# A change to a kernel

A Trainium2 kernel in raw Bass. Each change is traced through the code before it is run; then its result is given, and at the end why.

## The inputs

From the reference program:

~~~python
kernel_name = 'mk_conv_seq_d1_conv_nchw256_r4_8aa79f'
~~~

The reference program's inputs, by name, type and shape:

~~~text
x: float32 [16, 64, 16, 16]
L0_conv_norm1_g: float32 [64]
L0_conv_norm1_b: float32 [64]
L0_conv_in_w: float32 [192, 64]
L0_conv_in_b: float32 [192]
L0_conv_out_w: float32 [64, 64]
L0_conv_out_b: float32 [64]
L0_conv_proj_w: float32 [64, 64]
L0_conv_proj_b: float32 [64]
L0_conv_norm2_g: float32 [64]
L0_conv_norm2_b: float32 [64]
L0_conv_fc1_w: float32 [256, 64]
L0_conv_fc1_b: float32 [256]
L0_conv_fc2_w: float32 [64, 256]
L0_conv_fc2_b: float32 [64]
~~~

## The kernel

This version passes the check below. Parts that the changes do not touch are left out, as marked.

~~~python
from contextlib import ExitStack
import numpy as np
import concourse.bass as bass
from concourse import mybir
F32 = mybir.dt.float32
F32R = mybir.dt.float32r
ALU = mybir.AluOpType
ACT = mybir.ActivationFunctionType
AX = mybir.AxisListType
B, C, HH, WW = 16, 64, 16, 16
WIN, SHIFT = 8, 4
HEADS = 8
D = C // HEADS
HIDDEN = 4 * C
EPS = 1e-6
P = 128
TOK = HH * WW
TILES = B // 2
L = WIN * WIN
BLK = TOK // P
GRP = BLK * 2
SLOTS = 4
RG = SLOTS * D
M2 = HIDDEN // P
STEP = 2 * TOK
STEPS = TILES // 2
ALL = TILES * TOK
QB = 4
VB = 5
AHEAD = 3
NV = 10
B1, BQK, QS, BV, OUTB, PROJB, B2, FC2B, FC1B = 0, 1, 2, 3, 4, 5, 6, 7, 8
E_VEC = 0
E_SEL = E_VEC + NV
E_SPREAD = E_SEL + 8
E_ONES = E_SPREAD + 16
E_SLOT = E_ONES + 2
E_ROW = E_SLOT + SLOTS
E_G1 = E_ROW + 2
E_IN = E_G1 + 2
EARLY = E_IN + 3 * C
LATE = HIDDEN + M2 * C + 2 * P + C
def swin_block_kernel(nc, x_tok_d, x_ch_d, early_d, ident_d, late_d, out_d):
    ctx = ExitStack()
    with ctx:
        def sb(name, shape, dtype=F32):
            return ctx.enter_context(nc.sbuf_tensor(name, shape, dtype))
        def bank(name, n=1):
            return ctx.enter_context(nc.psum_tensor(name, [P, n, 512], F32))
        def sem(name):
            return ctx.enter_context(nc.semaphore(name))
# ... lines 52 to 81 left out
        minus_sel = sb("minus_sel", [P, 4, 2, L], F32R)
# ... lines 83 to 90 left out
        qk = sb("qk", [P, QB, 2, TOK])
# ... lines 92 to 96 left out
        probs = sb("probs", [P, 2, 1024])
# ... lines 98 to 112 left out
        ps_t = bank("ps_t", 2)
        ps_m = bank("ps_m", 2)
        ps_u = bank("ps_u")
        ps_o = bank("ps_o")
# ... lines 117 to 146 left out
        qk_projected = sem("qk_projected")
        v_projected = sem("v_projected")
        qk_first_copied = sem("qk_first_copied")
        qk_copied = sem("qk_copied")
        v_copied = sem("v_copied")
# ... lines 152 to 161 left out
        probs_done = sem("probs_done")
        values_weighed = sem("values_weighed")
        sums_transposed = sem("sums_transposed")
# ... lines 165 to 168 left out
        y_done = sem("y_done")
        y_squared = sem("y_squared")
# ... lines 171 to 175 left out
        y_rstd_wide = sem("y_rstd_wide")
        y_rstd_spread = sem("y_rstd_spread")
        z_done = sem("z_done")
        fc1_done = sem("fc1_done")
        gelu_done = sem("gelu_done")
# ... lines 181 to 184 left out
        XTOK = [(0, 1), (1, 2), (2, 4), (4, 8)]
        def xtok_load(k):
            return next(i for i, (a, b) in enumerate(XTOK) if a <= k < b)
        def tile_ok(k):
            return 0 <= k < TILES
        def tokens(k):
            return slice(k * TOK, (k + 1) * TOK)
        def score_bank(k, w):
            return ps_t if k == 0 and w == 1 else ps_s
        def store_parts(s):
            return [(0, STEP // 2), (STEP // 2, STEP)] if s == STEPS - 1 else [(0, STEP)]
        def spread_bank(k):
            if k < TILES - 3:
                return ps_m[:, 1, :]
            return (ps_m[:, 0, :], ps_o[:, 0, :], ps_o[:, 0, TOK:])[k - TILES + 3]
        def fc1_bank(s, m):
            return (ps_s, ps_t, ps_m)[(2 * s + m) % 3]
        def fc2_bank(s, a=0):
            return ps_o if s == 2 else ps_m if a else ps_u
        block = ctx.enter_context(nc.Block())
        @block.sync
        def _(sp):
            def mask_heads(k, dst, src, done, heads=SLOTS):
                b = k % QB
                sp.wait_ge(qk_copied, k + 1)
                if k < QB:
                    sp.wait_ge(masked_zeroed[k], 1)
                else:
                    sp.wait_ge(scores_shifted, 2 * (k - QB) + 2)
                for h in range(heads):
                    sp.dma_start(masked[dst + h:dst + C:SLOTS, b, h], qk[src + h:src + C:SLOTS, b]).then_inc(done, 16)
            for i, (a, b) in enumerate(XTOK[:2]):
                sp.dma_start(x_tok[:, a * TOK:b * TOK], x_tok_d[:, a * TOK:b * TOK]).then_inc(xtok_loaded[i], 16)
            mask_heads(0, C, 0, q_masked[0], 2)
            for k in range(1, TILES):
                mask_heads(k, 0, C, k_masked[k % QB], 2 if k in (1, 2) else SLOTS)
                mask_heads(k, C, 0, q_masked[k % QB])
            for s in range(STEPS):
# ... lines 223 to 228 left out
        def _(pe):
            def warm_up(products, ps=ps_t):
                for _ in range(products):
                    nc.tensor.matmul(ps[:, 0, 0:P], zeros[:], zeros[:], start=True, stop=True)
            def x_transpose(k):
                if k == 0:
                    pe.wait_ge(x_first_scaled, 1)
                    pe.wait_ge(ident_loaded, 16)
                else:
                    pe.wait_ge(x_scaled, k)
                if k >= 1:
                    pe.wait_ge(v_copied, 2 * k)
                for n in range(BLK):
                    ins = nc.tensor.transpose(ps_m[:, 0, n * P:(n + 1) * P],
                                              xhat[:, k % 2, n * P:(n + 1) * P], ident)
                ins.then_inc(x_transposed, 1)
            def project_qk(k):
                pe.wait_ge(xn_copied, k + 1)
                if k >= 2 * AHEAD + 1:
                    pe.wait_ge(z_done, k - 2 * AHEAD)
                for w in range(2):
                    r = slice(C * w, C * w + C)
                    for s in range(2):
                        ins = nc.tensor.matmul(ps_m[C * s:C * s + C, w, 0:TOK], w_qkv[r, C * s:C * s + C],
                                               xn[r, k % 2, :], start=True, stop=True, tile_position=(C * w, C * s))
                ins.then_inc(qk_projected, 1)
            def project_v(k):
                if k in (0, TILES - 1):
                    pe.wait_ge(qk_copied, k + 1)
                if k == TILES - 1:
                    pe.wait_ge(z_done, 2)
                for n in range(BLK):
                    for w in range(2):
                        r = slice(C * w, C * w + C)
                        for u in range(2):
                            t = slice((2 * n + u) * L, (2 * n + u + 1) * L)
                            ins = nc.tensor.matmul(ps_m[C * u:C * u + C, w, TOK + n * C:TOK + (n + 1) * C],
                                                   xn[r, k % 2, t], w_qkv[r, 2 * C:3 * C],
                                                   start=True, stop=True, tile_position=(C * w, C * u))
                ins.then_inc(v_projected, 1)
            def project_qkv(k):
                project_qk(k)
                project_v(k)
            def score_unit(ps, base, stationary, k, w, n, g, u):
                b = k % QB
                r = base + RG * g
                t = slice((2 * n + u) * L, (2 * n + u + 1) * L)
                return nc.tensor.matmul(ps[L * u:L * u + L, g, n * TOK:(n + 1) * TOK], qk[r:r + RG, b, w, t],
                                        masked[r:r + RG, b, :, w, t], start=(n == 0), stop=True,
                                        skip_group_check=True, tile_position=(r, L * u))
            def scores_ready(k, w):
                if k == 0:
                    pe.wait_ge(k_masked_dve, w + 1)
                    pe.wait_ge(k_masked_act, w + 1)
                elif w == 0:
                    pe.wait_ge(k_masked[k % QB], 64 * (k // QB) + (0, 32, 32, 64)[k % QB])
                if k in (1, 2) and w == 0:
                    pe.wait_ge(k_masked_dve, 2 + k)
                if k >= 1:
                    pe.wait_ge(max_found, 2 * k + w)
            def scores_t_ready(k, w):
                if w == 0:
                    pe.wait_ge(q_masked[k % QB], 64 * (k // QB) + (64 if k % QB else 32))
                if k == 0:
                    pe.wait_ge(q_masked_act, w + 1)
                if k + w == 0:
                    pe.wait_ge(max_found, 2)
                if k + w >= 1:
                    pe.wait_ge(probs_done, 2 * k + w)
            def scores(k, w):
                scores_ready(k, w)
                for n in range(BLK):
                    for g in range(2):
                        for u in range(2):
                            ins = score_unit(score_bank(k, w), 0, qk, k, w, n, g, u)
                ins.then_inc(scores_done, 1)
            def scores_both(k, w, j, v):
                scores_ready(k, w)
                scores_t_ready(j, v)
                for n in range(BLK):
                    for g in range(2):
                        for u in range(2):
                            ins = score_unit(ps_s, 0, qk, k, w, n, g, u)
                    if n == BLK - 1:
                        ins.then_inc(scores_done, 1)
                    for g in range(2):
                        for u in range(2):
                            score_unit(ps_t, C, qk, j, v, n, g, u)
            def scores_t(j, w):
                scores_t_ready(j, w)
                for n in range(BLK):
                    for g in range(2):
                        for u in range(2):
                            score_unit(ps_t, C, qk, j, w, n, g, u)
            def shift_scores(k, w):
                if w == 0:
                    pe.wait_ge(max_spread, k + 1)
                if k + w == 0:
                    pe.wait_ge(minus_sel_made, 1)
                for g in range(2):
                    ins = nc.tensor.matmul(ps_t[:, g, :], minus_sel[:, 2 * w + g].rearrange("q u j -> q (u j)"),
                                           max_x[:, k % 2, :], start=False, stop=True, skip_group_check=True)
                ins.then_inc(scores_shifted, 1)
            def weigh_values(k, w):
                pe.wait_ge(probs_done, 2 * k + w + 1)
                if w == 0:
                    pe.wait_ge(v_copied, 2 * k + 2)
                    if k >= 1:
                        pe.wait_ge(sums_transposed, k)
                    if k in (0, VB - 1):
                        pe.wait_ge(vz_set, 4 if k else 2)
                u5 = ps_u[:, 0, :].rearrange("q (w n e g i) -> q w n e g i", w=2, n=BLK, e=2, g=2)
                for g in range(2):
                    for n in range(BLK):
                        for h in range(SLOTS):
                            c = ((g * BLK + n) * SLOTS + h) * L
                            ins = nc.tensor.matmul(u5[32 * h:32 * h + 32, w, n, :, g, :],
                                                   vz[:, k % VB, w, n, SLOTS * g + h, :], probs[:, w, c:c + L],
                                                   start=True, stop=True, tile_position=(0, 32 * h))
                ins.then_inc(values_weighed, 1)
            def project_out(k):
                pe.wait_ge(attn_done, k + 1)
                if k == 0:
                    pe.wait_ge(late_weights_made, 6)
                    pe.wait_ge(w_fc1_made, 1)
                if k >= 1:
                    pe.wait_ge(y_var_done, k)
                o4 = ps_o[:, 0, 0:TOK].rearrange("q (n u i) -> q n u i", n=BLK, u=2)
                for u in range(2):
                    for j in range(4):
                        w, c = j // 2, 32 * (j % 2)
                        ins = nc.tensor.matmul(o4[32 * j:32 * j + 32, :, u, :], w_out[:, u, c:c + 32],
                                               attn[:, w * P:(w + 1) * P], start=True, stop=True, tile_position=(0, 32 * j))
                ins.then_inc(out_projected, 1)
            def y_sum(k):
                pe.wait_ge(y_done, k + 1)
                pe.wait_ge(y_squared, k + 1)
                for n in range(BLK):
                    for s in range(2):
                        for j in range(4):
                            c = n * P + 32 * j
                            src = y_sq[:, c:c + 32] if s else y_all[:, k * TOK + c:k * TOK + c + 32]
                            ins = nc.tensor.matmul(ps_o[32 * j:32 * j + 32, 0, 4 * n + 2 * s:4 * n + 2 * s + 2], src, ones2,
                                                   start=True, stop=True, tile_position=(0, 32 * j))
                ins.then_inc(y_summed, 1)
            def y_spread(k):
                pe.wait_ge(y_rstd_wide, k + 1)
                if k < TILES - 3:
                    pe.wait_ge(v_copied, 2 * min(k + 2 * AHEAD + 1, TILES - (k == 1)))
                    if k == 1:
                        pe.wait_ge(qk_copied, TILES)
                    if k >= 1:
                        pe.wait_ge(z_done, k)
                elif k == TILES - 2:
                    pe.wait_ge(y_var_done, TILES)
                for n in range(BLK):
                    ins = nc.tensor.transpose(spread_bank(k)[:, n * P:(n + 1) * P], rstd2_x[:, k % 2, n, :], ident)
                ins.then_inc(y_rstd_spread, 1)
            def fc1(s, m):
                i = 2 * s + m
                pe.wait_ge(z_done, max(2 * s + 2, TILES - 2 if i == 2 else 0))
                if i == 0:
                    pe.wait_ge(w_fc1_made, 1)
                if i == 1:
                    pe.wait_ge(probs_done, 2 * TILES)
                if i >= 3:
                    pe.wait_ge(gelu_done, i - 2)
                for w in range(2):
                    r = slice(C * w, C * w + C)
                    ins = nc.tensor.matmul(fc1_bank(s, m)[:, w, :], w_fc1[r, m * P:(m + 1) * P],
                                           z_all[r, s * STEP:(s + 1) * STEP],
                                           start=True, stop=True, tile_position=(C * w, 0))
                ins.then_inc(fc1_done, 1)
            def fc2(s):
                pe.wait_ge(gelu_done, 2 * s + 2)
                if s == 0:
                    pe.wait_ge(sums_transposed, TILES)
                if s == 1:
                    pe.wait_ge(result_done, 1)
                if s == STEPS - 1:
                    pe.wait_ge(result_done, 2)
                for a, b in store_parts(s):
                    for m in range(M2):
                        for w in range(2):
                            ins = nc.tensor.matmul(fc2_bank(s, a)[C * w:C * w + C, 0, a:b], w_fc2_t[:, m * C:(m + 1) * C],
                                                   hidden[:, s % 2, m, w, a:b], start=(m == 0), stop=(m == M2 - 1),
                                                   tile_position=(0, C * w), skip_group_check=True)
                    ins.then_inc(fc2_done, 1)
            def late_products_out():
                pe.wait_ge(late_loaded, 16)
                pe.wait_ge(b_qk_made, 1)
                nc.tensor.matmul(ps_o[:, 0, 0:C], out_w_x, proj_w_t, start=True, stop=True)
                for w in range(2):
                    nc.tensor.matmul(ps_o[C * w:C * w + C, 0, C:C + 1], proj_w_t, vec[0:C, OUTB:OUTB + 1],
                                     start=True, stop=True)
            def late_products_bias():
                for m in range(M2):
                    nc.tensor.matmul(ps_o[:, 0, C + 1 + m:C + 2 + m], w_fc1_t[0:C, m * P:(m + 1) * P],
                                     vec[0:C, B2:B2 + 1], start=True, stop=True)
                nc.tensor.matmul(ps_o[:, 0, C + 3:C + 4], w_v_x, vec[0:C, B1:B1 + 1],
                                 start=True, stop=True).then_inc(late_products_done, 1)
            def fc1_mean():
                pe.wait_ge(w_fc1_scaled, 1)
                pe.wait_ge(late_weights_made, 5)
                nc.tensor.matmul(ps_o[:, 0, TOK:2 * TOK], mean_w[:], w_fc1_s[:],
                                 start=True, stop=True).then_inc(w_fc1_mean_done, 1)
            def bias_of_v():
                pe.wait_ge(late_weights_made, 5)
                for w in range(2):
                    ins = nc.tensor.matmul(ps_o[C * w:C * w + C, 0, C + 4:C + 5], w_out[:, 0, :], b_v[:],
                                           start=True, stop=True)
                ins.then_inc(late_products_done, 1)
            def first_slot():
                scores_t(0, 0)
                x_transpose(2)
                shift_scores(0, 0)
                project_qkv(2)
                scores_both(1, 0, 0, 1)
                shift_scores(0, 1)
                x_transpose(3)
                weigh_values(0, 0)
                scores(1, 1)
                project_qkv(3)
                late_products_bias()
            def slot(t):
                more = tile_ok(t + 1)
                if more:
                    scores_both(t + 1, 0, t, 0)
                else:
                    scores_t(t, 0)
                if t == 1:
                    x_transpose(AHEAD + 1)
                shift_scores(t, 0)
                if t == 1:
                    weigh_values(0, 1)
                if t + AHEAD == TILES - 1:
                    project_qk(t + AHEAD)
                elif tile_ok(t + AHEAD):
                    project_qkv(t + AHEAD)
                elif t + AHEAD == TILES:
                    project_v(TILES - 1)
                if t >= 2:
                    weigh_values(t - 1, 1)
                    project_out(t - 2)
                if not more:
                    fc1(0, 0)
                if more:
                    scores_both(t + 1, 1, t, 1)
                else:
                    scores_t(t, 1)
                shift_scores(t, 1)
                if t == 1:
                    fc1_mean()
                    bias_of_v()
                if tile_ok(t + AHEAD + 1):
                    x_transpose(t + AHEAD + 1)
                if t >= AHEAD:
                    y_spread(t - AHEAD)
                weigh_values(t, 0)
                if t >= 2:
                    y_sum(t - 2)
            pe.wait_ge(zeros_set, 1)
            warm_up(8)
            pe.wait_ge(early_loaded, 16)
            nc.tensor.matmul(ps_o[:, 0, 0:1], w_in_t[0:C, 0:2 * C], vec[0:C, B1:B1 + 1],
                             start=True, stop=True).then_inc(bias_product_done, 1)
            warm_up(3)
            pe.wait_ge(mean_w_set, 1)
            pe.wait_ge(w_in_scaled, 1)
            nc.tensor.matmul(ps_u[:, 0, 0:3 * C], mean_w[:], w_scaled[:],
                             start=True, stop=True).then_inc(w_in_mean_done, 1)
            warm_up(1)
            x_transpose(0)
            warm_up(2)
            pe.wait_ge(w_qkv_made, 1)
            project_qk(0)
            late_products_out()
            warm_up(2)
            project_v(0)
            scores(0, 0)
            x_transpose(1)
            scores(0, 1)
            project_qkv(1)
            warm_up(2, ps_u)
            first_slot()
            for t in range(1, TILES):
                slot(t)
            weigh_values(TILES - 1, 1)
            project_out(TILES - 2)
            fc1(0, 1)
            y_spread(TILES - 3)
            y_sum(TILES - 2)
            fc1(1, 0)
            project_out(TILES - 1)
            fc1(1, 1)
            y_sum(TILES - 1)
            fc2(0)
            fc1(2, 0)
            fc1(2, 1)
            y_spread(TILES - 2)
            y_spread(TILES - 1)
            fc2(1)
            fc1(3, 0)
            fc1(3, 1)
            fc2(2)
            fc2(3)
        @block.vector
        def _(dve):
            def groups(ap):
                return ap.rearrange("q (n c) -> q n c", n=GRP)
            def ln1_stats(k):
                b = k % 2
                dve.wait_ge(xtok_loaded[xtok_load(k)], 16)
                if k >= 3:
                    dve.wait_ge(x_var_done, k - 2)
                for n in range(GRP):
                    c = k * TOK + n * C
                    nc.vector.bn_stats(stats1[:, b, n, :], x_tok[:, c:c + C]).then_inc(x_stats_done, 1)
                dve.wait_ge(x_stats_done, GRP * k + GRP)
                for n in range(GRP):
                    ins = nc.vector.bn_aggr(mv1[:, b, n, :], stats1[:, b, n, :])
                ins.then_inc(x_moments_done, 1)
            def ln1_var_first():
                dve.wait_ge(x_moments_done, 1)
                nc.vector.tensor_scalar(var1[:, 0, :], mv1[:, 0, :, 1], EPS, None, op0=ALU.add).then_inc(x_first_var_done, 1)
            def ln1_scale_first():
                dve.wait_ge(x_rstd_done, 1)
                nc.vector.tensor_tensor(groups(xhat[:, 0, :]), groups(x_tok[:, tokens(0)]),
                                        rstd1[:, 0, :].unsqueeze(2).to_broadcast([P, GRP, C]),
                                        op=ALU.mult).then_inc(x_first_scaled, 1)
            def find_max(k, w):
                dve.wait_ge(scores_done, 2 * k + w + 1)
                if k >= 1:
                    dve.wait_ge(max_transposed, k)
                nc.vector.tensor_reduce(row_max[:, 16 * w:16 * w + 16],
                                        score_bank(k, w)[:].rearrange("q g (h j) -> q (g h) j", j=L),
                                        axis=AX.X, op=ALU.max).then_inc(max_found, 1)
            def transpose_max(k):
                dve.wait_ge(max_found, 2 * k + 2)
                if k >= 1:
                    dve.wait_ge(max_spread, k)
                nc.vector.transpose(max_t[:], row_max[:]).then_inc(max_transposed, 1)
            def transpose_sums(k):
                dve.wait_ge(values_weighed, 2 * k + 2)
                if k >= 1:
                    dve.wait_ge(attn_scaled, k)
                nc.vector.transpose(sums[:].rearrange("q n r -> q (n r)"), ps_u[:, 0, :]).then_inc(sums_transposed, 1)
            def invert_sums(k):
                dve.wait_ge(sums_transposed, k + 1)
                nc.vector.reciprocal(recip[:], sums[:, :, 2 * D:2 * D + 2]).then_inc(recip_done, 1)
            def scale_attn(k):
                dve.wait_ge(recip_done, k + 1)
                if k >= 1:
                    dve.wait_ge(attn_done, k)
                nc.vector.tensor_tensor(attn_tok[:].rearrange("q n (u d) -> q n u d", u=2),
                                        sums[:, :, 0:2 * D].rearrange("q n (u d) -> q n u d", u=2),
                                        recip[:].unsqueeze(3).to_broadcast([P, 16, 2, D]),
                                        op=ALU.mult).then_inc(attn_scaled, 1)
            def transpose_attn(k):
                dve.wait_ge(attn_scaled, k + 1)
                if k >= 1:
                    dve.wait_ge(out_projected, k)
                nc.vector.transpose(attn[:], attn_tok[:].rearrange("q n e -> q (n e)")).then_inc(attn_done, 1)
            def residual(k):
                dve.wait_ge(out_projected, k + 1)
                if k == 0:
                    dve.wait_ge(xch_loaded, 16)
                    dve.wait_ge(late_weights_made, 6)
                nc.vector.scalar_tensor_tensor(y_all[:, tokens(k)], ps_o[:, 0, 0:TOK], b_out[:, 0:1], x_ch[:, tokens(k)],
                                               op0=ALU.add, op1=ALU.add).then_inc(y_done, 1)
            def ln2_var(k):
                o = ps_o[:, 0, 0:8].rearrange("q (n s w) -> q n s w", n=BLK, s=2)
                dve.wait_ge(y_summed, k + 1)
                if k >= TILES - 2:
                    dve.wait_ge(y_var_done, k)
                    nc.vector.tensor_copy(y_mean[:], o[:, :, 0, :]).then_inc(y_mean_done, 1)
                    dve.wait_ge(y_mean_done, k - TILES + 3)
                    nc.vector.tensor_tensor(y_msq[:], y_mean[:], y_mean[:], op=ALU.mult).then_inc(y_msq_done, 1)
                dve.wait_ge(y_msq_done, k + 1)
                if k >= 1:
                    dve.wait_ge(y_rstd_done, k)
                nc.vector.scalar_tensor_tensor(y_var[:], o[:, :, 1, :], EPS, y_msq[:],
                                               op0=ALU.add, op1=ALU.subtract).then_inc(y_var_done, 1)
            def ln2_scale(k):
                dve.wait_ge(y_rstd_spread, TILES if k == TILES - 2 else k + 1)
                nc.vector.tensor_tensor(z_all[:, tokens(k)], y_all[:, tokens(k)], spread_bank(k)[:, 0:TOK],
                                        op=ALU.mult).then_inc(z_done, 1)
            def mask_k_first(w):
                if w == 0:
                    dve.wait_ge(qk_first_copied, 1)
                else:
                    dve.wait_ge(qk_copied, 1)
                for h in range(3):
                    ins = nc.vector.tensor_scalar(masked[0:C, 0, h, w], qk[C:P, 0, w], slot_mask[C:P, h:h + 1], None,
                                                  op0=ALU.mult)
                ins.then_inc(k_masked_dve, 1)
            def late_weights():
                dve.wait_ge(late_products_done, 1)
                for u in range(2):
                    nc.vector.tensor_scalar(w_out[:, u, :], ps_o[:, 0, 0:C], row_mask[:, u:u + 1], None,
                                            op0=ALU.mult).then_inc(late_weights_made, 1)
                nc.vector.tensor_tensor(b_fc1[:], ps_o[:, 0, C + 1:C + 1 + M2], vec[:, FC1B:FC1B + M2],
                                        op=ALU.add).then_inc(late_weights_made, 1)
                nc.vector.tensor_tensor(b_out[:], ps_o[:, 0, C:C + 1], vec[:, PROJB:PROJB + 1],
                                        op=ALU.add).then_inc(late_weights_made, 1)
                nc.vector.tensor_tensor(b_v[:], ps_o[:, 0, C + 3:C + 4], vec[:, BV:BV + 1],
                                        op=ALU.add).then_inc(late_weights_made, 1)
            def late_bias():
                dve.wait_ge(late_weights_made, 5)
                dve.wait_ge(late_products_done, 2)
                nc.vector.tensor_tensor(b_out[:], b_out[:], ps_o[:, 0, C + 4:C + 5], op=ALU.add).then_inc(late_weights_made, 1)
                dve.wait_ge(w_fc1_mean_done, 1)
                dve.wait_ge(w_fc1_scaled, 1)
                nc.vector.tensor_tensor(w_fc1[:], w_fc1_s[:], ps_o[:, 0, TOK:2 * TOK],
                                        op=ALU.subtract).then_inc(w_fc1_made, 1)
            def set_ones(first, last):
                v = vz[:, first:last].rearrange("q b w n h e -> q (b w n h) e")
                for u in range(2):
                    nc.vector.memset(v[L * u:L * u + L, :, 2 * D + u:2 * D + u + 1], 1.0).then_inc(vz_set, 1)
            def spread_max_dve(k):
                dve.wait_ge(max_transposed, k + 1)
                nc.vector.tensor_tensor(max_x[:, k, :].rearrange("q (n i) -> q n i", n=16),
                                        max_t[:].unsqueeze(1).to_broadcast([P, 16, 32]),
                                        spread16.unsqueeze(2).to_broadcast([P, 16, 32]),
                                        op=ALU.mult).then_inc(max_spread, 1)
            def mask_k_half(k):
                dve.wait_ge(qk_copied, k + 1)
                dve.wait_ge(masked_zeroed[k], 1)
                for h in (2, 3):
                    ins = nc.vector.tensor_scalar(masked[0:C, k, h], qk[C:P, k], slot_mask[C:P, h:h + 1], None,
                                                  op0=ALU.mult)
                ins.then_inc(k_masked_dve, 1)
            def finish(s):
                dve.wait_ge(y_done, 2 * s + 2)
                if s >= 2:
                    dve.wait_ge(stored[s - 2], 16)
                for i, (a, b) in enumerate(store_parts(s)):
                    dve.wait_ge(fc2_done, s + 1 + i)
                    nc.vector.scalar_tensor_tensor(result[:, s % 2, a:b], fc2_bank(s, a)[:, 0, a:b], vec[:, FC2B:FC2B + 1],
                                                   y_all[:, s * STEP + a:s * STEP + b],
                                                   op0=ALU.add, op1=ALU.add).then_inc(result_done, 1)
            def slot(t):
                if tile_ok(t - AHEAD):
                    ln2_var(t - AHEAD)
                if tile_ok(t - AHEAD - 1):
                    ln2_scale(t - AHEAD - 1)
                if tile_ok(t + 1):
                    find_max(t + 1, 0)
                if t == 0:
                    mask_k_half(2)
                if t >= 1 and tile_ok(t + AHEAD + 2):
                    ln1_stats(t + AHEAD + 2)
                if tile_ok(t - 1):
                    transpose_sums(t - 1)
                if tile_ok(t - 2):
                    residual(t - 2)
                if tile_ok(t - 1):
                    invert_sums(t - 1)
                if tile_ok(t + 1):
                    find_max(t + 1, 1)
                    transpose_max(t + 1)
                if t == 0:
                    spread_max_dve(1)
                    late_weights()
                    dve.wait_ge(vz_zeroed, VB)
                    set_ones(VB - 1, VB)
                if tile_ok(t - 1):
                    scale_attn(t - 1)
                    transpose_attn(t - 1)
                if t == 1:
                    late_bias()
# ... lines 700 to 712 left out
            dve.wait_ge(w_in_scaled, 1)
            nc.vector.tensor_tensor(w_qkv[:], w_scaled[:], ps_u[:, 0, 0:3 * C], op=ALU.subtract).then_inc(w_qkv_made, 1)
            dve.wait_ge(bias_product_done, 1)
            nc.vector.tensor_scalar(b_qk[:], ps_o[:, 0, 0:1], vec[:, BQK:BQK + 1], vec[:, QS:QS + 1],
                                    op0=ALU.add, op1=ALU.mult).then_inc(b_qk_made, 1)
            ln1_stats(2)
# ... lines 719 to 723 left out
            transpose_max(0)
            spread_max_dve(0)
            mask_k_half(1)
            ln1_stats(4)
            ln1_stats(5)
            dve.wait_ge(vz_zeroed, VB - 1)
            set_ones(0, VB - 1)
            for t in range(TILES):
                slot(t)
            ln2_scale(TILES - 4)
            ln2_var(TILES - 3)
            transpose_sums(TILES - 1)
            invert_sums(TILES - 1)
            residual(TILES - 2)
            scale_attn(TILES - 1)
            ln2_scale(TILES - 3)
            transpose_attn(TILES - 1)
            ln2_var(TILES - 2)
            residual(TILES - 1)
            ln2_var(TILES - 1)
            finish(0)
            ln2_scale(TILES - 2)
            ln2_scale(TILES - 1)
            finish(1)
            finish(2)
            finish(3)
        @block.scalar
        def _(act):
            def copy_xn(k):
                act.wait_ge(x_transposed, k + 1)
                if k >= 2:
                    act.wait_ge(v_projected, k - 1)
                nc.scalar.activation(xn[:, k % 2, :], ps_m[:, 0, 0:TOK], ACT.Copy).then_inc(xn_copied, 1)
            def copy_qk(k):
                if k < TILES - 1:
                    act.wait_ge(v_projected, k + 1)
                else:
                    act.wait_ge(qk_projected, k + 1)
                if k >= QB:
                    act.wait_ge(scores_shifted, 2 * (k - QB) + 2)
                nc.scalar.activation(qk[:, k % QB], ps_m[:, :, 0:TOK], ACT.Identity,
                                     bias=b_qk[:, 0:1]).then_inc(qk_copied, 1)
            def copy_qk_first():
                act.wait_ge(qk_projected, 1)
                act.wait_ge(b_qk_made, 1)
                for w in range(2):
                    nc.scalar.activation(qk[:, 0, w], ps_m[:, w, 0:TOK], ACT.Identity,
                                         bias=b_qk[:, 0:1]).then_inc(qk_copied if w else qk_first_copied, 1)
            def copy_v(k):
                act.wait_ge(v_projected, k + 1)
                if k < VB:
                    act.wait_ge(vz_zeroed, k + 1)
                else:
                    act.wait_ge(values_weighed, 2 * (k - VB) + 2)
                for u in range(2):
                    r = slice(L * u, L * u + L)
                    nc.scalar.activation(
                        vz[r, k % VB, :, :, :, D * u:D * u + D].rearrange("q w n h d -> q w (n h) d"),
                        ps_m[r, :, TOK:TOK + P].rearrange("q w (m d) -> q w m d", d=D),
                        ACT.Copy).then_inc(v_copied, 1)
            def exponentiate(k, w):
                act.wait_ge(scores_shifted, 2 * k + w + 1)
                if k >= 1:
                    act.wait_ge(values_weighed, 2 * (k - 1) + w + 1)
                nc.scalar.activation(probs[:, w, :], ps_t[:].rearrange("q g c -> q (g c)"), ACT.Exp).then_inc(probs_done, 1)
            def square_y(k):
                act.wait_ge(y_done, k + 1)
                if k >= 1:
                    act.wait_ge(y_summed, k)
                nc.scalar.activation(y_sq[:], y_all[:, tokens(k)], ACT.Square).then_inc(y_squared, 1)
            def mask_k_first():
                act.wait_ge(qk_copied, 1)
                act.wait_ge(masked_zeroed[0], 1)
                for w in range(2):
                    nc.scalar.activation(masked[0:C, 0, 3, w], qk[C:P, 0, w], ACT.Copy,
                                         scale=slot_mask[C:P, 3:4]).then_inc(k_masked_act, 1)
            def mask_q_first(w):
                for h in (2, 3):
                    ins = nc.scalar.activation(masked[C:P, 0, h, w], qk[0:C, 0, w], ACT.Copy, scale=slot_mask[0:C, h:h + 1])
                ins.then_inc(q_masked_act, 1)
            def square_mean(k):
                act.wait_ge(y_summed, k + 1)
                if k >= 1:
                    act.wait_ge(y_var_done, k)
                nc.scalar.activation(y_msq[:], ps_o[:, 0, 0:8].rearrange("q (n s w) -> q n s w", n=BLK, s=2)[:, :, 0, :],
                                     ACT.Square).then_inc(y_msq_done, 1)
            def gelu(s, m):
                act.wait_ge(fc1_done, 2 * s + m + 1)
                if s == 0 and m == 0:
                    act.wait_ge(late_weights_made, 3)
                if s >= 2:
                    act.wait_ge(fc2_done, s - 1)
                nc.scalar.activation(hidden[:, s % 2, m], fc1_bank(s, m)[:], ACT.Gelu,
                                     bias=b_fc1[:, m:m + 1]).then_inc(gelu_done, 1)
            def slot(t):
                exponentiate(t, 0)
                if tile_ok(t + AHEAD):
                    copy_qk(t + AHEAD)
                if t + AHEAD < TILES - 1:
                    copy_v(t + AHEAD)
                if t + AHEAD == TILES:
                    copy_v(TILES - 1)
                if tile_ok(t - 2):
                    square_y(t - 2)
                exponentiate(t, 1)
                if tile_ok(t + AHEAD + 1):
                    copy_xn(t + AHEAD + 1)
                if tile_ok(t - 2):
                    square_mean(t - 2)
            act.dma_start(early[:], early_d).then_inc(early_loaded, 16)
            act.dma_start(ident_sb[:], ident_d).then_inc(ident_loaded, 16)
            for i, (a, b) in enumerate(XTOK[2:], 2):
                act.dma_start(x_tok[:, a * TOK:b * TOK], x_tok_d[:, a * TOK:b * TOK]).then_inc(xtok_loaded[i], 16)
                if i == 2:
                    act.dma_start(late[:], late_d).then_inc(late_loaded, 16)
            act.dma_start(x_ch[:], x_ch_d).then_inc(xch_loaded, 16)
            act.wait_ge(early_loaded, 16)
            nc.scalar.activation(minus_sel[:].rearrange("q a u j -> q (a u) j"), sel8.unsqueeze(2).to_broadcast([P, 8, L]),
                                 ACT.Copy).then_inc(minus_sel_made, 1)
            copy_xn(0)
            copy_qk_first()
            mask_k_first()
            copy_v(0)
            mask_q_first(0)
            copy_xn(1)
            mask_q_first(1)
            copy_qk(1)
            copy_v(1)
            act.wait_ge(late_loaded, 16)
            nc.scalar.activation(w_fc1_s[:], w_fc1_t, ACT.Copy, scale=g2).then_inc(w_fc1_scaled, 1)
            copy_xn(2)
# ... lines 855 to 874 left out
        def _(pool):
            def groups(ap):
                return ap.rearrange("q (n c) -> q n c", n=GRP)
            def ln1_rstd(k):
                b = k % 2
                if k == 0:
                    pool.wait_ge(x_first_var_done, 1)
                else:
                    pool.wait_ge(x_moments_done, k + 1)
                    nc.gpsimd.tensor_scalar(var1[:, b, :], mv1[:, b, :, 1], 1.0, EPS,
                                            op0=ALU.mult, op1=ALU.add).then_inc(x_var_done, 1)
                    pool.wait_ge(x_var_done, k)
                nc.gpsimd.tensor_tensor(rstd1[:, b, :], var1[:, b, :], minus_half[:], op=ALU.pow).then_inc(x_rstd_done, 1)
            def ln1_scale(k):
                b = k % 2
                pool.wait_ge(x_rstd_done, k + 1)
                if k >= 2:
                    pool.wait_ge(x_transposed, k - 1)
                nc.gpsimd.tensor_tensor(groups(xhat[:, b, :]), groups(x_tok[:, tokens(k)]),
                                        rstd1[:, b, :].unsqueeze(2).to_broadcast([P, GRP, C]),
                                        op=ALU.mult).then_inc(x_scaled, 1)
            def spread_max(k):
                pool.wait_ge(max_transposed, k + 1)
                if k >= 2:
                    pool.wait_ge(scores_shifted, 2 * (k - 2) + 2)
                nc.gpsimd.tensor_tensor(max_x[:, k % 2, :].rearrange("q (n i) -> q n i", n=16),
                                        max_t[:].unsqueeze(1).to_broadcast([P, 16, 32]),
                                        spread16.unsqueeze(2).to_broadcast([P, 16, 32]),
                                        op=ALU.mult).then_inc(max_spread, 1)
            def ln2_rstd(k):
                pool.wait_ge(y_var_done, k + 1)
                if k >= 1:
                    pool.wait_ge(y_rstd_wide, k)
                nc.gpsimd.tensor_tensor(rstd2[:].rearrange("q n w -> q (n w)"), y_var[:].rearrange("q n w -> q (n w)"),
                                        minus_half[:], op=ALU.pow).then_inc(y_rstd_done, 1)
            def ln2_widen(k):
                pool.wait_ge(y_rstd_done, k + 1)
                if k >= 2:
                    pool.wait_ge(y_rstd_spread, k - 1)
                nc.gpsimd.tensor_scalar(rstd2_x[:, k % 2].rearrange("q n (w c) -> q n w c", w=2),
                                        rstd2[:].unsqueeze(3).to_broadcast([P, BLK, 2, C]), 1.0, None,
                                        op0=ALU.mult).then_inc(y_rstd_wide, 1)
            def zero_values(b):
                nc.gpsimd.memset(vz[:, b].rearrange("q w n h e -> q (w n h e)"), 0.0).then_inc(vz_zeroed, 1)
            def slot(t):
                if tile_ok(t - AHEAD):
                    ln2_rstd(t - AHEAD)
                    ln2_widen(t - AHEAD)
                if tile_ok(t + AHEAD + 2):
                    ln1_rstd(t + AHEAD + 2)
                    ln1_scale(t + AHEAD + 2)
                if t >= 1 and tile_ok(t + 1):
                    spread_max(t + 1)
            def zero_masked(b):
                nc.gpsimd.memset(masked[:, b].rearrange("q h w t -> q (h w t)"), 0.0).then_inc(masked_zeroed[b], 1)
# ... lines 930 to 954 left out
def kernel(**inputs):
# ... lines 956 to 977 left out
    def twice(v):
        return np.concatenate([v, v], 0)
# ... lines 980 to 992 left out
    for name, v in (("x_tok_d", x_tok), ("x_ch_d", x_ch), ("early_d", early), ("ident_d", ident), ("late_d", late)):
        arrays[name] = np.ascontiguousarray(v)
        args.append(nc.dram_tensor(name, v.shape, mybir.dt.from_np(v.dtype), kind="ExternalInput").ap())
    args.append(nc.dram_tensor("out_d", (P, ALL), F32, kind="ExternalOutput").ap())
# ... lines 997 to 1002 left out
~~~

## The check

Each version is built for the chip and then run in the instruction-level simulator with its race detector on. The run must end, and the outputs must be finite and agree with the reference within bounds. A version can fail by a data race, a semaphore race, a deadlock, NaN or inf, wrong values, a read of memory that it has not written, or a refusal by the build. The simulator fills memory that was never written with NaN and refuses most reads of bytes that still belong to an earlier tile. The race detector takes semaphore waits and drains, with what follows from them, as order. Queue order serves between TensorE's matmuls and transposes, except in the row-tile case below; on another engine it does not order a compute instruction's write after an earlier compute instruction's read, whatever the distance. It also counts as data races, when nothing orders them, two engines on one PSUM bank and 32-partition quadrant, reads included; two matmuls from different row tiles of one tiling mode into one bank and quadrant; and two Pool instructions in which different Q7 cores both read or both write the same 16 partitions, the cores being counted from each operand's start partition. A wait on an engine's compute instruction covers its earlier compute instructions. Most reads of SBUF or PSUM bytes last written under another tensor's name are refused, padding included.

## Change 1, to the kernel above

~~~diff
--- before.py
+++ after.py
@@ -191,12 +191,16 @@
             return slice(k * TOK, (k + 1) * TOK)
         def score_bank(k, w):
             return ps_t if k == 0 and w == 1 else ps_s
+        def scores_t_bank(k, w):
+            return ps_m if k >= TILES - 3 and w == 1 else ps_t
         def store_parts(s):
             return [(0, STEP // 2), (STEP // 2, STEP)] if s == STEPS - 1 else [(0, STEP)]
         def spread_bank(k):
-            if k < TILES - 3:
+            if k < 2:
                 return ps_m[:, 1, :]
-            return (ps_m[:, 0, :], ps_o[:, 0, :], ps_o[:, 0, TOK:])[k - TILES + 3]
+            if k == TILES - 3:
+                return ps_u[:, 0, :]
+            return ps_o[:, 0, 0:] if k == TILES - 2 else ps_o[:, 0, TOK:]
         def fc1_bank(s, m):
             return (ps_s, ps_t, ps_m)[(2 * s + m) % 3]
         def fc2_bank(s, a=0):
@@ -253,10 +257,8 @@
                                                xn[r, k % 2, :], start=True, stop=True, tile_position=(C * w, C * s))
                 ins.then_inc(qk_projected, 1)
             def project_v(k):
-                if k in (0, TILES - 1):
-                    pe.wait_ge(qk_copied, k + 1)
-                if k == TILES - 1:
-                    pe.wait_ge(z_done, 2)
+                if k == 0:
+                    pe.wait_ge(qk_copied, 1)
                 for n in range(BLK):
                     for w in range(2):
                         r = slice(C * w, C * w + C)
@@ -293,8 +295,13 @@
                     pe.wait_ge(q_masked_act, w + 1)
                 if k + w == 0:
                     pe.wait_ge(max_found, 2)
-                if k + w >= 1:
-                    pe.wait_ge(probs_done, 2 * k + w)
+                if k + w >= 1 and scores_t_bank(k, w) is ps_t:
+                    pe.wait_ge(probs_done, 2 * k + w - (k > TILES - 3))
+                if k == TILES - 3 and w == 1:
+                    pe.wait_ge(v_copied, 2 * TILES)
+                    pe.wait_ge(z_done, 2)
+                if k > TILES - 3 and w == 1:
+                    pe.wait_ge(probs_done, 2 * k)
             def scores(k, w):
                 scores_ready(k, w)
                 for n in range(BLK):
@@ -313,20 +320,20 @@
                         ins.then_inc(scores_done, 1)
                     for g in range(2):
                         for u in range(2):
-                            score_unit(ps_t, C, qk, j, v, n, g, u)
+                            score_unit(scores_t_bank(j, v), C, qk, j, v, n, g, u)
             def scores_t(j, w):
                 scores_t_ready(j, w)
                 for n in range(BLK):
                     for g in range(2):
                         for u in range(2):
-                            score_unit(ps_t, C, qk, j, w, n, g, u)
+                            score_unit(scores_t_bank(j, w), C, qk, j, w, n, g, u)
             def shift_scores(k, w):
                 if w == 0:
                     pe.wait_ge(max_spread, k + 1)
                 if k + w == 0:
                     pe.wait_ge(minus_sel_made, 1)
                 for g in range(2):
-                    ins = nc.tensor.matmul(ps_t[:, g, :], minus_sel[:, 2 * w + g].rearrange("q u j -> q (u j)"),
+                    ins = nc.tensor.matmul(scores_t_bank(k, w)[:, g, :], minus_sel[:, 2 * w + g].rearrange("q u j -> q (u j)"),
                                            max_x[:, k % 2, :], start=False, stop=True, skip_group_check=True)
                 ins.then_inc(scores_shifted, 1)
             def weigh_values(k, w):
@@ -348,6 +355,8 @@
                 ins.then_inc(values_weighed, 1)
             def project_out(k):
                 pe.wait_ge(attn_done, k + 1)
+                if k >= 4:
+                    pe.wait_ge(z_done, min(k - 1, TILES - 3))
                 if k == 0:
                     pe.wait_ge(late_weights_made, 6)
                     pe.wait_ge(w_fc1_made, 1)
@@ -373,12 +382,14 @@
                 ins.then_inc(y_summed, 1)
             def y_spread(k):
                 pe.wait_ge(y_rstd_wide, k + 1)
-                if k < TILES - 3:
-                    pe.wait_ge(v_copied, 2 * min(k + 2 * AHEAD + 1, TILES - (k == 1)))
+                if k < 2:
+                    pe.wait_ge(v_copied, 2 * (k + 2 * AHEAD + 1))
                     if k == 1:
-                        pe.wait_ge(qk_copied, TILES)
-                    if k >= 1:
-                        pe.wait_ge(z_done, k)
+                        pe.wait_ge(z_done, 1)
+                elif k < TILES - 3:
+                    pe.wait_ge(y_done, k + 2)
+                elif k == TILES - 3:
+                    pe.wait_ge(sums_transposed, TILES)
                 elif k == TILES - 2:
                     pe.wait_ge(y_var_done, TILES)
                 for n in range(BLK):
@@ -386,11 +397,11 @@
                 ins.then_inc(y_rstd_spread, 1)
             def fc1(s, m):
                 i = 2 * s + m
-                pe.wait_ge(z_done, max(2 * s + 2, TILES - 2 if i == 2 else 0))
+                pe.wait_ge(z_done, 2 * s + 2)
                 if i == 0:
                     pe.wait_ge(w_fc1_made, 1)
-                if i == 1:
-                    pe.wait_ge(probs_done, 2 * TILES)
+                if i in (1, 2):
+                    pe.wait_ge(probs_done, 2 * TILES - 2 + i)
                 if i >= 3:
                     pe.wait_ge(gelu_done, i - 2)
                 for w in range(2):
@@ -402,7 +413,7 @@
             def fc2(s):
                 pe.wait_ge(gelu_done, 2 * s + 2)
                 if s == 0:
-                    pe.wait_ge(sums_transposed, TILES)
+                    pe.wait_ge(z_done, TILES - 2)
                 if s == 1:
                     pe.wait_ge(result_done, 1)
                 if s == STEPS - 1:
@@ -461,12 +472,8 @@
                 shift_scores(t, 0)
                 if t == 1:
                     weigh_values(0, 1)
-                if t + AHEAD == TILES - 1:
-                    project_qk(t + AHEAD)
-                elif tile_ok(t + AHEAD):
+                if tile_ok(t + AHEAD):
                     project_qkv(t + AHEAD)
-                elif t + AHEAD == TILES:
-                    project_v(TILES - 1)
                 if t >= 2:
                     weigh_values(t - 1, 1)
                     project_out(t - 2)
@@ -516,14 +523,14 @@
             weigh_values(TILES - 1, 1)
             project_out(TILES - 2)
             fc1(0, 1)
+            fc1(1, 0)
             y_spread(TILES - 3)
             y_sum(TILES - 2)
-            fc1(1, 0)
+            fc1(1, 1)
             project_out(TILES - 1)
-            fc1(1, 1)
+            fc1(2, 0)
             y_sum(TILES - 1)
             fc2(0)
-            fc1(2, 0)
             fc1(2, 1)
             y_spread(TILES - 2)
             y_spread(TILES - 1)
@@ -736,8 +743,8 @@
             invert_sums(TILES - 1)
             residual(TILES - 2)
             scale_attn(TILES - 1)
+            transpose_attn(TILES - 1)
             ln2_scale(TILES - 3)
-            transpose_attn(TILES - 1)
             ln2_var(TILES - 2)
             residual(TILES - 1)
             ln2_var(TILES - 1)
@@ -755,10 +762,7 @@
                     act.wait_ge(v_projected, k - 1)
                 nc.scalar.activation(xn[:, k % 2, :], ps_m[:, 0, 0:TOK], ACT.Copy).then_inc(xn_copied, 1)
             def copy_qk(k):
-                if k < TILES - 1:
-                    act.wait_ge(v_projected, k + 1)
-                else:
-                    act.wait_ge(qk_projected, k + 1)
+                act.wait_ge(v_projected, k + 1)
                 if k >= QB:
                     act.wait_ge(scores_shifted, 2 * (k - QB) + 2)
                 nc.scalar.activation(qk[:, k % QB], ps_m[:, :, 0:TOK], ACT.Identity,
@@ -785,7 +789,7 @@
                 act.wait_ge(scores_shifted, 2 * k + w + 1)
                 if k >= 1:
                     act.wait_ge(values_weighed, 2 * (k - 1) + w + 1)
-                nc.scalar.activation(probs[:, w, :], ps_t[:].rearrange("q g c -> q (g c)"), ACT.Exp).then_inc(probs_done, 1)
+                nc.scalar.activation(probs[:, w, :], scores_t_bank(k, w)[:].rearrange("q g c -> q (g c)"), ACT.Exp).then_inc(probs_done, 1)
             def square_y(k):
                 act.wait_ge(y_done, k + 1)
                 if k >= 1:
@@ -819,10 +823,7 @@
                 exponentiate(t, 0)
                 if tile_ok(t + AHEAD):
                     copy_qk(t + AHEAD)
-                if t + AHEAD < TILES - 1:
                     copy_v(t + AHEAD)
-                if t + AHEAD == TILES:
-                    copy_v(TILES - 1)
                 if tile_ok(t - 2):
                     square_y(t - 2)
                 exponentiate(t, 1)
~~~

### Trace

1. Hunks in order, with TILES = 8.
- `scores_t_bank` is new: (5,1), (6,1), (7,1) use `ps_m`, the rest `ps_t`.
- `spread_bank`: k = 0,1 use `ps_m` bank 1; k = 5 uses `ps_u`; k = 6 uses `ps_o` columns 0 on; k = 2,3,4,7 use `ps_o` columns 256 on.
- `project_v`: waits on `qk_copied` 8 and `z_done` 2 go for k = 7.
- `scores_t_ready`: new counts of `probs_done`, `v_copied`, `z_done`.
- `scores_both`, `scores_t`, `shift_scores`, `exponentiate`: follow the new bank function.
- `project_out`: `z_done` wait for k >= 4.
- `y_spread`: new waits per k.
- `fc1`, `fc2`: changed waits.
- TensorE `slot`: `project_qkv(7)` whole in slot 4. Tail: fc1 calls moved earlier.
- VectorE tail: `transpose_attn(7)` before `ln2_scale(5)`.
- ScalarE: `copy_qk(7)` waits `v_projected` 8, `copy_v(7)` moves to slot 4.

2. Is `project_v(7)` safe in slot 4 without its waits? It writes `ps_m` columns 256:384. `x_transpose(7)` waited `v_copied` 14, so `copy_v(6)` is finished, and `project_qk(7)` waits `z_done` 7-6 = 1, so the read of `y_spread(0)` in bank 1 is over. `copy_qk(7)` now waits `v_projected` 8, so ScalarE touches neither bank while TensorE writes. `copy_v(7)` needs `values_weighed` 2*2+2 = 6, met by `weigh_values(2, 1)` in slot 3. Closed.

3. `y_spread(0)` waits `v_copied` 14; `y_spread(1)` waits `v_copied` 16 and `z_done` 1. The wait for 16 covers the earlier `copy_qk(7)` on ScalarE. `ps_m` bank 1 is then free.

4. Scores in `ps_m`. (5,1), slot 5: `v_copied` 16 and `z_done` 2 cover the copies and `ln2_scale(1)`. VectorE reaches that at the head of its slot 5 from `y_summed` 3 and `y_rstd_spread` 2, both of TensorE slot 4, so no cycle. (6,1) waits `probs_done` 12, which is exp (5,1); (7,1) waits 14, exp (6,1). `ps_t`: (6,0) waits 12-1 = 11, exp (5,0); (7,0) waits 13, exp (6,0). `fc1(0, 1)` on `ps_t` waits 15, `fc1(1, 0)` on `ps_m` waits 16. Each count names the last reader of its bank.

5. Accumulation: unit n = 0 starts with `start=True`, n = 1 writes disjoint columns, and the shift adds with `start=False` to the same `scores_t_bank(k, w)`. Between them on `ps_m` nothing else writes: `x_transpose` ends in slot 3, `y_spread` k < 2 in slot 4. The sums survive.

6. Spread in `ps_o`, first trip k = 2, TensorE slot 5. Order there: `project_out(3)`, ..., `y_spread(2)`, `weigh_values(5, 0)`, `y_sum(3)`. `pe.wait_ge(y_done, k + 2)` = 4 makes `residual(3)` finished; `y_rstd_wide` 3 implies `ln2_var(2)` and `square_mean(2)` finished. Then `y_sum(3)` writes columns 0:8 of the same bank while `ln2_scale(2)` may want columns 256:512. VectorE slot 6 runs `ln2_var(3)` first, whose `dve.wait_ge(y_summed, k + 1)` = 4 and `y_msq_done` 4 put both `y_sum(3)` and the ScalarE read ahead of `ln2_scale(2)`. `project_out(4)` waits `z_done` min(3,5) = 3. That trip is ordered on both sides.

7. Middle trip k = 3: `y_spread(3)` waits `y_done` 5; `ln2_var(4)` (`y_summed` 5) precedes `ln2_scale(3)` in VectorE slot 7; `project_out(5)` waits `z_done` 4. Ordered too.

8. Last trip k = 4, TensorE slot 7: `y_spread(4)` waits `y_rstd_wide` 5 and `y_done` 6, then `weigh_values(7, 0)`, then `y_sum(5)`. Is VectorE's order still variance before scale? After the slot loop the code reads `ln2_scale(TILES - 4)` and then `ln2_var(TILES - 3)`: the scale of 4 comes before the variance of 5. `ln2_scale(4)` waits only `y_rstd_spread` 5, given by `y_spread(4)`, ahead of `y_sum(5)`. VectorE's other waits in slot 7 (`y_summed` 5, `values_weighed` 14, `out_projected` 6) do not reach `y_summed` 6.

9. Does the other direction order it, `ln2_scale(4)` before `y_sum(5)`? TensorE's waits before `y_sum(5)` include `z_done` at most 4, `attn_done` 6 and `y_var_done` 5 (`project_out(5)`), `max_spread` 8, `y_rstd_wide` 5, `probs_done` 15, `v_copied` 16, `sums_transposed` 7 (VectorE slot 7, before `residual(5)`), `y_done` 6, `y_squared` 6. The last two come from `residual(5)` and `square_y(5)`, both before or independent of `ln2_scale(4)`. `z_done` 5 is first waited by `project_out(6)`, after `y_sum(5)`. No path exists.

10. So TensorE writes `ps_o` columns 0:8 in all four quadrants while VectorE may read columns 256:512 of that bank. `ps_o = bank("ps_o")` is one 2 KiB bank. The Trainium skill's PSUM page says different addresses in one bank and quadrant still collide between two engines. In addition, ScalarE `square_mean(5)` waits `y_summed` 6 and `y_var_done` 5 and reads the same bank, also unordered with `ln2_scale(4)`. In the version before, spread 4 lay in `ps_m`, so the VectorE order was harmless.

11. Remaining places. `y_spread(5)` on `ps_u` waits `sums_transposed` 8; `fc2(0)` on `ps_u` waits `z_done` 6. `fc1(2, 0)` needs `z_done` 6 from `ln2_scale(5)`, whose spread is issued earlier. `project_out(7)` needs `attn_done` 8, `z_done` 5 and `y_var_done` 7, all reachable from earlier TensorE work. `y_spread(6)` still waits `y_var_done` 8. No cycle appears. The ScalarE tail and lines 700 to 712 are left out; nothing printed there would order step 9.

12. Forecast: values would probably be right and the run would end, but the unordered pair `y_sum(5)` / `ln2_scale(4)` on `ps_o`, with `square_mean(5)` beside it, is missing order on every schedule. A PSUM bank conflict reported as a data race is the expected first failure.

Verdict before the run: it fails with a data race (chance of passing: 4 in 100).

### Result

The version failed with a data race.

~~~text
PsumBankConflict: PSUM bank conflict (core 0): PE WRITE(ps_o) and the earlier DVE READ(ps_o) both use PSUM bank 7, partitions 0-31, and nothing orders them: the earlier instruction is DVE instruction #164 and engine PE is only synchronized with DVE instructions through #160.
Prior Instruction I-1616 : DVE TensorTensor wait:S[y_rstd_spread]>=5 out=[dt.float32@z_all_set+1024:[[2048, 128], [1, 256]]] in=[dt.float32@y_all_set+1024:[[2048, 128], [1, 256]], dt.float32@ps_o_set+256:[[512, 128], [1, 256]]] op=AluOpType.mult  update:S[z_done]++1
Current Instruction I-1134 :  PE Matmult wait:S[y_squared]>=6 out=[dt.float32@ps_o_set:[[512, 32], [1, 2]]] in=[dt.float32@early_set+34:[[236, 128], [1, 2]], dt.float32@y_all_set+1280:[[2048, 128], [1, 32]]] start_tensor_calc=True stop_tensor_calc=True tile_size=(128, 32) tile_position=(0, 0) 
~~~

## Trying a fix

Steps 8 to 10 found it: DVE #164 is `ln2_scale(4)`, I-1134 is a matmul of `y_sum(5)`, and PE is synchronized only through #160. The repair supplies the order used by trips 2 and 3, `ln2_var` before `ln2_scale`, which covers `square_mean(5)` too.

~~~diff
--- before.py
+++ after.py
@@ -738,6 +738,6 @@
             for t in range(TILES):
                 slot(t)
+            ln2_var(TILES - 3)
             ln2_scale(TILES - 4)
-            ln2_var(TILES - 3)
             transpose_sums(TILES - 1)
             invert_sums(TILES - 1)
~~~

`ln2_var(5)` waits `y_summed` 6 and `y_msq_done` 6, so `y_sum(5)` and `square_mean(5)` finish before `ln2_scale(4)` reads. On the far side `project_out(6)` waits `z_done` 5. No cycle appears: nothing that TensorE, ScalarE or Pool needs before those signals waits for `z_done` 5. The remaining risk is a second conflict in the rearranged tail, or in the ScalarE tail that is left out. Chance of passing: 88 in 100.

The patched version passed the check.

The pass confirms that running `ln2_var(TILES - 3)` before `ln2_scale(TILES - 4)` removes the reported race and that no deadlock follows, though the patched version was not run on a chip. The swap cures the fault with waits already in the code, and every bank choice of the change stays. It gives up the chance for `ln2_scale(4)` to run before `y_sum(5)` and `square_mean(5)` are done.

## Why change 1 failed

The deciding rule, from the check's description and the Trainium skill's PSUM page, is that two engines must be ordered on one bank and quadrant even at disjoint columns. Before the change the same VectorE order did no harm, because spread 4 lay in `ps_m[:, 1, :]`, which `y_sum` never writes. By that page an actual overlap on the chip raises `PSUM_COLLISION` and can corrupt the read.

The trace in hindsight. The forecast was right. Steps 8 and 9 decided it, and they hold: the signal for the scale precedes the sums, and TensorE has waited `z_done` no further than 4. Step 10's second pair, `square_mean(5)` with `ln2_scale(4)`, is also unordered in the printed waits, though the message does not name it; the patched version orders it through `y_msq_done` 6. Step 11 rested partly on left-out lines. The first result left the later tail accesses open; the pass of the patched version shows that the check finds no fault in them.

To carry over. When a PSUM tile moves into a bank that another engine's steps share, check every read and write of that bank, also at the loop's last trip and in the tail, where program order that supplied the ordering in earlier trips may be reversed.
